# A change to a kernel

A Trainium2 kernel in raw Bass. Each change is traced through the code before it is run; then its result is given, and at the end why.

## The inputs

From the reference program:

~~~python
kernel_name = 'mk_prb_d1_jaxref_r8_664e59'
_drawn_inputs = setup_inputs
def setup_inputs(seed: int=0):
    np.random.seed(seed)
    _w = jnp.asarray
    def _L0_attn_setup():
        import jax, jax.numpy as jnp
        import numpy as np
        ALPHA = 0.99
        EMBED_DIM = 128
        SEQ_LEN = 256
        BATCH = 4
        key = jax.random.key(seed)
        k1, k2, k3 = jax.random.split(key, 3)
        x = jax.random.normal(k1, (BATCH, SEQ_LEN, EMBED_DIM), dtype=jnp.float32)
        scale = 1.0 / np.sqrt(EMBED_DIM)
        W_qkv = jax.random.uniform(k2, (3 * EMBED_DIM, EMBED_DIM), dtype=jnp.float32, minval=-scale, maxval=scale)
        b_qkv = jax.random.uniform(k3, (3 * EMBED_DIM,), dtype=jnp.float32, minval=-scale, maxval=scale)
        return {'x': x, 'W_qkv': W_qkv, 'b_qkv': b_qkv}
    _L0_attn_in = _L0_attn_setup()
    def _L0_ffn_setup():
        import jax, jax.numpy as jnp
        import numpy as np
        B, K, D = (128, 32, 128)
        E = 32
        H = int(D * 0.25)
        def _rsqrt_uniform(key, shape, d):
            bound = d ** (-0.5)
            return jax.random.uniform(key, shape, jnp.float32, -bound, bound)
        key = jax.random.key(seed)
        ks = jax.random.split(key, 7)
        return {'x': jax.random.normal(ks[0], (B, K, D), jnp.float32), 'router_w': _rsqrt_uniform(ks[1], (E, D), D), 'router_b': _rsqrt_uniform(ks[2], (E,), D), 'weights1': _rsqrt_uniform(ks[3], (E, D, H), H), 'bias1': _rsqrt_uniform(ks[4], (E, H), H), 'weights2': _rsqrt_uniform(ks[5], (E, H, D), D), 'bias2': _rsqrt_uniform(ks[6], (E, D), D)}
    _L0_ffn_in = _L0_ffn_setup()
    _d = {'L0_attn_x': _L0_attn_in['x'], 'L0_attn_W_qkv': _L0_attn_in['W_qkv'], 'L0_attn_b_qkv': _L0_attn_in['b_qkv'], 'L0_ffn_router_w': _L0_ffn_in['router_w'], 'L0_ffn_router_b': _L0_ffn_in['router_b'], 'L0_ffn_weights1': _L0_ffn_in['weights1'], 'L0_ffn_bias1': _L0_ffn_in['bias1'], 'L0_ffn_weights2': _L0_ffn_in['weights2'], 'L0_ffn_bias2': _L0_ffn_in['bias2']}
    _x0 = _d['L0_attn_x']
    _d['L0_attn_x'] = jax.random.normal(jax.random.fold_in(jax.random.key(seed), 1), (8, 256, 128), dtype=_x0.dtype)
    del _x0
    return _d
def setup_inputs(seed=0):
    import zlib
    import numpy as np
    out = dict(_drawn_inputs(seed))
    spreads = {}
    factors = {'L0_ffn_bias1': 8.0, 'L0_ffn_bias2': 3.534}
    for name, (base, spread) in spreads.items():
        noise = np.random.default_rng([zlib.crc32(name.encode()), seed]).standard_normal(out[name].shape)
        drawn = base * np.exp(spread * noise) if base else spread * noise
        out[name] = jnp.asarray(drawn.astype(out[name].dtype))
    for name, factor in factors.items():
        out[name] = (out[name] * factor).astype(out[name].dtype)
    return out
~~~

## The kernel

This version passes the check below. Parts that the changes do not touch are left out, as marked.

~~~python
from contextlib import ExitStack
import numpy as np
import concourse.bass as bass
from concourse import mybir
F32 = mybir.dt.float32
F32R = mybir.dt.float32r
BF16 = mybir.dt.bfloat16
ALU = mybir.AluOpType
ACT = mybir.ActivationFunctionType
AX = mybir.AxisListType
P = 128
D = 128
SEQ = 256
BATCH = 8
TOK = BATCH * SEQ
GT = 512
NG = TOK // GT
NT = GT // P
NS = GT // SEQ
E = 32
H = 32
EB = P // H
NB = E // EB
VW = D + E + 1
ALPHA = 0.99
EPS = 1e-5
WARM = 9
QUAD = 4
RP = QUAD
RH = NB
Q = QUAD
BR = 2 * E
HT = NT // 2
W1_ENDS = (QUAD, QUAD + 2, NB)
W2_ENDS = (QUAD, NB)
OFF = float(2.0 ** 120)
LOWEST = float(np.finfo(np.float32).min)
A_ID = 0
A_Q = A_ID + P
A_BQ = A_Q + D
A_BK = A_BQ + 1
A_K = A_BK + 1
A_ROW = A_K + D
A_W = A_ROW + VW
L_ROW = A_W
L_DESC = L_ROW + VW
L_GATE = L_DESC + E
L_B2 = L_GATE + E // QUAD
L_B1 = L_B2 + D
L_UNIT = L_B1 + H
L_W = L_UNIT + NB
S_G = 0
S_W = S_G + D
S_U = S_W + 1
S_C = S_U + 1 + D
def decay_mask():
    j, i = np.arange(P)[:, None], np.arange(SEQ)[None, :]
    decay = np.float32(ALPHA) ** np.maximum(i - j, 0).astype(np.float32)
    return np.where(i >= j, decay / np.float32(np.sqrt(D)), 0).astype(np.float32)
def expert_gates():
    row, col = np.arange(P)[:, None], np.arange(E // QUAD)[None, :]
    own = (col // EB * QUAD + row // E) * EB + col % EB
    return np.where(row % E == own, OFF, -OFF).astype(np.float32)
def wait(eng, sem, value):
    if value > 0:
        eng.wait_ge(sem, value)
def build(nc, x_d, xT_d, small_d, w1_d, weights_d, later_d, out_d):
    with ExitStack() as ctx:
        def sb(name, shape, dt=F32):
            return ctx.enter_context(nc.sbuf_tensor(name, shape, dt))
        def ps(name, shape=(P, GT), dt=F32):
            return ctx.enter_context(nc.psum_tensor(name, list(shape), dt))
        def sem(name):
            return ctx.enter_context(nc.semaphore(name))
        small = sb("small", [P, L_W])
        w1_first = sb("w1_first", [P, QUAD * P])
        weights = sb("weights", [P, (NB - QUAD) * P + NB * D])
        later = sb("later", [P, SEQ + TOK - GT])
        mask = later[:, 0:SEQ]
        ident_bf = sb("ident_bf", [P, P], BF16)
        w1_hi = sb("w1_hi", [P, E * H], F32R)
        w1_lo = sb("w1_lo", [P, E * H], F32R)
        w2_hi = sb("w2_hi", [P, NB * D], F32R)
        w2_lo = sb("w2_lo", [P, NB * D], F32R)
        row_w = small[:, A_ROW:A_W]
        row_b = small[:, L_ROW:L_DESC]
        g_hi = sb("g_hi", [P, D], F32R)
        g_lo = sb("g_lo", [P, D], F32R)
        u_col = sb("u_col", [P, 1])
        lean_b = sb("lean_b", [P, 1])
        bqk = sb("bqk", [P, 1])
        ones = sb("ones", [P, P])
        minus_half = sb("minus_half", [P, NT])
        warm = sb("warm", [P, 1])
        b2_parts = sb("b2_parts", [P, D], F32R)
        b1_hi = sb("b1_hi", [P, H], F32R)
        gate = sb("gate", [P, NB // QUAD, EB, H], F32R)
        unit_hi = sb("unit_hi", [P, NB], F32R)
        unit_rest = sb("unit_rest", [P, NB, 2], F32R)
        rest_out = sb("rest_out", [P, 1])
        rest_back = sb("rest_back", [P, 1])
        x_first = sb("x_first", [P, GT])
        xT_hi = sb("xT_hi", [P, TOK], F32R)
        xT_lo = sb("xT_lo", [P, TOK], F32R)
        route = sb("route", [P, TOK], F32R)
        x_byT = sb("x_byT", [P, TOK])
        attT = sb("attT", [P, TOK])
        outT = sb("outT", [P, TOK])
        stats = sb("stats", [P, NT, 6])
        mv = sb("mv", [P, NT, 2])
        var_eps = sb("var_eps", [P, NT])
# ... lines 112 to 129 left out
        sc0_lo = sb("sc0_lo", [P, NS, SEQ], F32R)
        sc1 = sb("sc1", [P, NS, P])
        hid_hi = sb("hid_hi", [P, RH, GT], F32R)
        hid_lo = sb("hid_lo", [P, RH, GT], F32R)
        ps_hid = [ps(f"ps_hid{i}") for i in range(RP)]
        ps_y = ps("ps_y")
        ps_t = ps("ps_t")
        ps_a = ps("ps_a")
        ps_b = ps("ps_b")
        x0_in, later_in, xT_in = [sem(name) for name in ("x0_in", "later_in", "xT_in")]
        small_in, w1_in, weights_in = [sem(name) for name in ("small_in", "w1_in", "weights_in")]
        out_stored = sem("out_stored")
        ones_ready, half_set, bqk_ready, setup_mm, rowb_ready = [
            sem(name) for name in ("ones_ready", "half_set", "bqk_ready", "setup_mm", "rowb_ready")]
        warm_done = sem("warm_done")
        g_hi_ready, g_lo_ready, roww_ready, u_ready, ident_ready = [
            sem(name) for name in ("g_hi_ready", "g_lo_ready", "roww_ready", "u_ready", "ident_ready")]
        w1_hi_ready, w1_lo_ready, w2_hi_ready, w2_lo_ready = [
            sem(name) for name in ("w1_hi_ready", "w1_lo_ready", "w2_hi_ready", "w2_lo_ready")]
        b2_hi_ready, b2_ready, b1_ready, gate_ready, unit_ready, rest_mm, rest_ready = [
            sem(name) for name in ("b2_hi_ready", "b2_ready", "b1_ready", "gate_ready", "unit_ready",
                                   "rest_mm", "rest_ready")]
        stats_step, eps_ready, rstd_ready, xn_ready = [
            sem(name) for name in ("stats_step", "eps_ready", "rstd_ready", "xn_ready")]
        xT_mm, xT_ready, xT_late_ready, xT_hi_ready, xT_lo_ready = [
            sem(name) for name in ("xT_mm", "xT_ready", "xT_late_ready", "xT_hi_ready", "xT_lo_ready")]
        rows_mm, lean_ready, v_ready, v_hi_ready, v_lo_ready = [
            sem(name) for name in ("rows_mm", "lean_ready", "v_ready", "v_hi_ready", "v_lo_ready")]
        key_mm, key_ready, key_hi_ready, key_lo_ready = [
            sem(name) for name in ("key_mm", "key_ready", "key_hi_ready", "key_lo_ready")]
        argmax_step, onehot_ready, route_mm, route_ready = [
            sem(name) for name in ("argmax_step", "onehot_ready", "route_mm", "route_ready")]
        sc_mm, sc_ready, sc_hi_ready, sc_lo_ready = [
            sem(name) for name in ("sc_mm", "sc_ready", "sc_hi_ready", "sc_lo_ready")]
        att_mm, att_ready, out_ready, half_mm, half_ready = [
            sem(name) for name in ("att_mm", "att_ready", "out_ready", "half_mm", "half_ready")]
        hid_mm, hid_hi_ready, hid_lo_ready, hid_used = [
            sem(name) for name in ("hid_mm", "hid_hi_ready", "hid_lo_ready", "hid_used")]
        last = NG - 1
        def cols(t, n):
            return t[:, bass.ts(n, GT)]
        def x_tile(n, t):
            if n == 0:
                return x_first[:, t * P:(t + 1) * P]
            return later[:, SEQ + (n - 1) * GT + t * P:SEQ + (n - 1) * GT + (t + 1) * P]
        def w1_cols(w):
            if w.stop <= QUAD * P:
                return w1_first[:, w]
            return weights[:, w.start - QUAD * P:w.stop - QUAD * P]
        def w2_cols(w):
            return weights[:, (NB - QUAD) * P + w.start:(NB - QUAD) * P + w.stop]
        def half(t, h):
            return t[:, last * GT + h * GT // 2:last * GT + (h + 1) * GT // 2]
        def last_y(h):
            return (ps_y, ps_a)[h][:, 0:GT // 2]
        def first(h):
            return slice(h * GT // 2, (h + 1) * GT // 2)
        xk_first = [ps_t[:, 0:GT // 2], ps_y[:, 0:GT // 2]]
        set_up, set_up_late = ps_hid[QUAD - 1], ps_hid[QUAD - 2]
        def hid_bank(k):
            return ps_hid[k % RP][:]
        def route_bank(n):
            return ps_y if n == 0 else ps_t
        def piece_of(ends, piece):
            return slice((0, *ends)[piece] * P, ends[piece] * P)
        def pieces_for(ends, b):
            return 1 + sum(b >= end for end in ends)
        block = ctx.enter_context(nc.Block())
        @block.sync
        def _(sp):
            sp.dma_start(x_first[:], x_d).then_inc(x0_in, 16)
            sp.wait_ge(x0_in, 16)
            sp.dma_start(w1_first[:], w1_d).then_inc(w1_in, 16)
            sp.dma_start(weights[:], weights_d).then_inc(weights_in, 16)
            sp.dma_start(later[:], later_d).then_inc(later_in, 16)
            sp.dma_start(x_byT[:], xT_d).then_inc(xT_in, 16)
            for n in range(last):
                sp.wait_ge(out_ready, n + 1)
                sp.dma_start(cols(out_d, n), cols(outT, n)).then_inc(out_stored, 16)
            for h in range(2):
                sp.wait_ge(half_ready, h + 1)
                sp.dma_start(half(out_d, h), half(outT, h)).then_inc(out_stored, 16)
            sp.wait_ge(out_stored, 16 * (NG + 1))
        @block.gpsimd
        def _(pool):
            pool.memset(ones[:], 1.0).then_inc(ones_ready, 1)
            pool.memset(minus_half[:], -0.5).then_inc(half_set, 1)
            def norm_scale(n):
                wait(pool, eps_ready, n + 2)
                pool.tensor_tensor(rstd[:], var_eps[:], minus_half[:], ALU.pow).then_inc(rstd_ready, 1)
            def norm_scale_first(h):
                tiles = slice(h * HT, (h + 1) * HT)
                wait(pool, eps_ready, h + 1)
                pool.tensor_tensor(rstd[:, tiles], var_eps[:, tiles], minus_half[:, tiles],
                                   ALU.pow).then_inc(rstd_ready, 1)
            def split_values(n):
                wait(pool, v_hi_ready, n + 1)
                wait(pool, att_mm, n - 1)
                pool.tensor_tensor(v_lo[n % 2][:], v[n % 2][:, 0:NT:2, :], v_hi[n % 2][:].bitcast(F32),
                                   ALU.subtract).then_inc(v_lo_ready, 1)
            def split_keys(n):
                wait(pool, key_hi_ready, n + 1)
                wait(pool, sc_mm, n)
                pool.tensor_tensor(keyT_lo[:], keyT[:, 0:NT:2, :], keyT_hi[:].bitcast(F32),
                                   ALU.subtract).then_inc(key_lo_ready, 1)
            def split_scores(n):
                wait(pool, sc_hi_ready, n + 1)
                wait(pool, att_mm, n)
                pool.tensor_tensor(sc0_lo[:], sc0[:], sc0_hi[:].bitcast(F32),
                                   ALU.subtract).then_inc(sc_lo_ready, 1)
            def split_w1(piece):
                w = piece_of(W1_ENDS, piece)
                wait(pool, w1_hi_ready, min(piece, 1) + 1)
                pool.tensor_tensor(w1_lo[:, w], w1_cols(w), w1_hi[:, w].bitcast(F32),
                                   ALU.subtract).then_inc(w1_lo_ready, 1)
            def split_w2(piece):
                w = piece_of(W2_ENDS, piece)
                wait(pool, w2_hi_ready, piece + 1)
                pool.tensor_tensor(w2_lo[:, w], w2_cols(w), w2_hi[:, w].bitcast(F32),
                                   ALU.subtract).then_inc(w2_lo_ready, 1)
            pool.wait_ge(half_set, 1)
            norm_scale_first(0)
            norm_scale_first(1)
            split_w1(0)
            pool.wait_ge(gate_ready, 1)
            split_keys(0)
            split_w1(1)
            split_w1(2)
            norm_scale(1)
            pool.wait_ge(xn_ready, 2 * NT)
            split_w2(0)
            split_values(0)
            split_scores(0)
            split_w2(1)
            norm_scale(2)
            split_values(1)
            split_keys(1)
            for g in range(1, NG):
                split_scores(g)
                if g + 2 < NG:
                    norm_scale(g + 2)
                if g < last:
                    split_values(g + 1)
                    split_keys(g + 1)
        @block.scalar
        def _(act):
            def hidden_hi(g, b):
                k = g * NB + b
                wait(act, hid_mm, k + 1)
                wait(act, hid_used, k + 1 - RH)
                act.activation(hid_hi[:, b, :], hid_bank(k), ACT.Relu).then_inc(hid_hi_ready, 1)
            def evacuate_x(n):
                wait(act, xT_mm, n + 2)
                act.activation(xT[n % 2][:], ps_t[:], ACT.Copy).then_inc(xT_ready, 1)
                act.activation(cols(xT_hi, n), ps_t[:], ACT.Copy).then_inc(xT_hi_ready, 1)
            def value_hi(n):
                wait(act, v_ready, 2 * n + 2)
                wait(act, att_mm, n - 1)
                act.activation(v_hi[n % 2][:], v[n % 2][:, 0:NT:2, :], ACT.Copy).then_inc(v_hi_ready, 1)
            def evacuate_keys(n):
                wait(act, key_mm, n + 1)
                wait(act, sc_mm, n)
                wait(act, key_lo_ready, n)
                act.activation(keyT[:], ps_t[:], ACT.Identity, bias=u_col[:]).then_inc(key_ready, 1)
                act.activation(keyT_hi[:], ps_t[:].rearrange("p (t k) -> p t k", t=NT)[:, 0:NT:2, :],
                               ACT.Identity, bias=u_col[:]).then_inc(key_hi_ready, 1)
            def evacuate_route(n):
                wait(act, route_mm, n + 1)
                act.activation(cols(route, n), route_bank(n)[:], ACT.Copy).then_inc(route_ready, 1)
            def scores_hi(n):
                wait(act, sc_ready, n + 1)
                wait(act, att_mm, n)
                act.activation(sc0_hi[:], sc0[:], ACT.Copy).then_inc(sc_hi_ready, 1)
            act.wait_ge(ones_ready, 1)
            act.activation(warm[:], ones[:, 0:1], ACT.Relu).then_inc(warm_done, 1)
            act.wait_ge(warm_done, 1)
            act.dma_start(small[:], small_d).then_inc(small_in, 16)
            act.wait_ge(setup_mm, 1)
            act.activation(row_w[:, D + E:VW], set_up[:, S_W:S_U], ACT.Copy).then_inc(roww_ready, 1)
            act.activation(u_col[:], set_up[:, S_U:S_U + 1], ACT.Copy).then_inc(u_ready, 1)
            act.activation(g_hi[:], set_up[:, 0:D], ACT.Copy).then_inc(g_hi_ready, 1)
            act.wait_ge(xT_mm, 1)
            act.activation(xT[0][:, 0:HT, :], xk_first[0], ACT.Copy).then_inc(xT_ready, 1)
            act.activation(xT_hi[:, first(0)], xk_first[0], ACT.Copy).then_inc(xT_hi_ready, 1)
            act.wait_ge(w1_in, 16)
            w1_early, w1_rest = slice(0, W1_ENDS[0] * P), slice(W1_ENDS[0] * P, E * H)
            act.activation(w1_hi[:, w1_early], w1_cols(w1_early), ACT.Copy).then_inc(w1_hi_ready, 1)
            act.wait_ge(xT_late_ready, 1)
            act.activation(xT_hi[:, first(1)], xk_first[1], ACT.Copy).then_inc(xT_hi_ready, 1)
            act.wait_ge(setup_mm, 2)
            act.activation(lean_b[:], set_up_late[:, 0:1], ACT.Copy).then_inc(rowb_ready, 1)
            act.activation(b1_hi[:], small[:, L_B1:L_UNIT], ACT.Copy).then_inc(b1_ready, 1)
            act.activation(unit_hi[:], small[:, L_UNIT:L_W], ACT.Copy).then_inc(b1_ready, 1)
            act.activation(b2_parts[:], small[:, L_B2:L_B1], ACT.Copy).then_inc(b2_hi_ready, 1)
            act.wait_ge(weights_in, 16)
            act.activation(w1_hi[:, w1_rest], w1_cols(w1_rest), ACT.Copy).then_inc(w1_hi_ready, 1)
            act.wait_ge(u_ready, 1)
            evacuate_keys(0)
            evacuate_route(0)
            w2_early, w2_late = slice(0, W2_ENDS[0] * D), slice(W2_ENDS[0] * D, NB * D)
            act.activation(w2_hi[:, w2_early], w2_cols(w2_early), ACT.Copy).then_inc(w2_hi_ready, 1)
            for g in range(NG):
                n = g + 1
                for b in range(QUAD):
                    hidden_hi(g, b)
                if g == 0:
                    act.activation(w2_hi[:, w2_late], w2_cols(w2_late), ACT.Copy).then_inc(w2_hi_ready, 1)
                    value_hi(0)
                    act.wait_ge(rest_mm, 1)
                    act.activation(rest_out[:], ps_t[:, 0:1], ACT.Copy).then_inc(rest_ready, 1)
                    act.activation(rest_back[:], ps_t[:, 0:1], ACT.Copy, scale=-1.0).then_inc(rest_ready, 1)
                if g < last:
                    evacuate_x(n)
                scores_hi(g)
                for b in range(QUAD, NB):
                    hidden_hi(g, b)
                if g < last:
# ... lines 347 to 350 left out
        def _(dve):
            def hidden_lo(g, b):
                k = g * NB + b
                wait(dve, hid_hi_ready, k + 1)
                dve.scalar_tensor_tensor(hid_lo[:, b, :], hid_bank(k), unit_rest[:, b, 0:1].bitcast(F32),
                                         hid_hi[:, b, :].bitcast(F32), ALU.max, ALU.subtract).then_inc(hid_lo_ready, 1)
            def norm_sums(n):
                for t in range(NT):
                    part = dve.bn_stats(stats[:, t, :], x_tile(n, t))
                part.then_inc(stats_step, 1)
            def norm_moments(n):
                wait(dve, stats_step, 2 * n + 3)
                for t in range(NT):
                    part = dve.bn_aggr(mv[:, t, :], stats[:, t, :])
                part.then_inc(stats_step, 1)
                wait(dve, stats_step, 2 * n + 4)
                wait(dve, rstd_ready, n + 1)
                dve.tensor_scalar(var_eps[:], mv[:, :, 1], EPS, None, ALU.add).then_inc(eps_ready, 1)
            def norm_stats_first(h):
                tiles = range(h * HT, (h + 1) * HT)
                for t in tiles:
                    part = dve.bn_stats(stats[:, t, :], x_tile(0, t))
                part.then_inc(stats_step, 1)
                wait(dve, stats_step, 2 * h + 1)
                for t in tiles:
                    part = dve.bn_aggr(mv[:, t, :], stats[:, t, :])
                part.then_inc(stats_step, 1)
                wait(dve, stats_step, 2 * h + 2)
                dve.tensor_scalar(var_eps[:, tiles.start:tiles.stop], mv[:, tiles.start:tiles.stop, 1], EPS, None,
                                  ALU.add).then_inc(eps_ready, 1)
            def norm_apply(n, tiles=range(NT)):
                wait(dve, rstd_ready, n + 2 if tiles.start == 0 and n > 0 else tiles.stop // HT)
                wait(dve, xT_mm, n + 1 if n > 0 else 0)
                for t in tiles:
                    dve.tensor_scalar(xn[:, t, :], x_tile(n, t),
                                      mv[:, t, 0:1], rstd[:, t:t + 1], ALU.subtract,
                                      ALU.mult).then_inc(xn_ready, 1)
            def split_x(n):
                wait(dve, xT_hi_ready, n + 2)
                dve.tensor_tensor(cols(xT_lo, n), ps_t[:], cols(xT_hi, n).bitcast(F32),
                                  ALU.subtract).then_inc(xT_lo_ready, 1)
            def evacuate_leanings(n):
                wait(dve, rows_mm, 2 * n + 2)
                for k, bank in enumerate((ps_a, ps_b)):
                    dve.tensor_tensor(lean[:, 2 * k:2 * k + 2],
                                      bank[:].rearrange("p (t c) -> p t c", t=2)[:, :, D + E],
                                      lean_b[:].broadcast_to([P, 2]), ALU.add).then_inc(lean_ready, 1)
            def build_gate():
                shape = [P, E // QUAD, H]
                dve.tensor_tensor(gate[:].rearrange("p q e h -> p (q e) h"),
                                  b1_hi[:].bitcast(F32).unsqueeze(1).broadcast_to(shape),
                                  small[:, L_GATE:L_B2].unsqueeze(2).broadcast_to(shape),
                                  ALU.min).then_inc(gate_ready, 1)
            def evacuate_values(n):
                wait(dve, rows_mm, 2 * n + 2)
                wait(dve, att_mm, n - 1)
                wait(dve, v_lo_ready, n - 1)
                for k, bank in enumerate((ps_a, ps_b)):
                    dve.tensor_tensor(v[n % 2][:, 2 * k:2 * k + 2, :],
                                      bank[:].rearrange("p (t c) -> p t c", t=2)[:, :, 0:D],
                                      row_b[:, 0:D].unsqueeze(1).broadcast_to([P, 2, D]),
                                      ALU.add).then_inc(v_ready, 1)
            def top_logits(n, k):
                wait(dve, rows_mm, 2 * n + k + 1)
                for t in (2 * k, 2 * k + 1):
                    bank = (ps_a, ps_b)[k]
                    c = (t % 2) * SEQ + D
                    part = dve.tensor_tensor_reduce(logits[:, t, :], bank[:, c:c + E], row_b[:, D:D + E], 1.0,
                                                    LOWEST, ALU.add, ALU.max, top[:, t:t + 1])
                if k == 1:
                    part.then_inc(argmax_step, 1)
            def rank_top(n):
                wait(dve, argmax_step, 4 * n + 1)
                dve.tensor_tensor(is_top[:], logits[:], top[:].unsqueeze(2).broadcast_to([P, NT, E]),
                                  ALU.is_equal).then_inc(argmax_step, 1)
                wait(dve, argmax_step, 4 * n + 2)
                dve.tensor_tensor(rank[:], is_top[:],
                                  small[:, L_DESC:L_GATE].unsqueeze(1).broadcast_to([P, NT, E]),
                                  ALU.mult).then_inc(argmax_step, 1)
                wait(dve, argmax_step, 4 * n + 3)
                dve.tensor_reduce(top_rank[:], rank[:], AX.X, ALU.max).then_inc(argmax_step, 1)
                wait(dve, argmax_step, 4 * n + 4)
                wait(dve, route_mm, n)
                dve.tensor_tensor(onehot[:], rank[:].unsqueeze(2).broadcast_to([P, NT, Q, E]),
                                  top_rank[:].unsqueeze(2).unsqueeze(3).broadcast_to([P, NT, Q, E]),
                                  ALU.is_equal).then_inc(onehot_ready, 1)
            def mask_scores(n):
# ... lines 438 to 441 left out
                for s in range(NS):
                    dve.scalar_tensor_tensor(sc0[:, s, :], ps_a[:, s * SEQ:(s + 1) * SEQ],
                                             lean[:, 2 * s:2 * s + 1], mask,
                                             ALU.add, ALU.mult)
                for s in range(NS):
                    part = dve.scalar_tensor_tensor(sc1[:, s, :], ps_b[:, s * P:(s + 1) * P],
                                                    lean[:, 2 * s + 1:2 * s + 2], mask[:, 0:P],
                                                    ALU.add, ALU.mult)
                part.then_inc(sc_ready, 1)
            def add_attention(n):
                wait(dve, att_mm, n + 1)
                wait(dve, rest_ready, 2)
                dve.scalar_tensor_tensor(cols(attT, n), ps_t[:], rest_back[:], cols(x_byT, n), ALU.add,
                                         ALU.add).then_inc(att_ready, 1)
            def combine(g):
                wait(dve, att_ready, g + 1)
                wait(dve, hid_used, NB * (g + 1))
                dve.scalar_tensor_tensor(cols(outT, g), ps_y[:], rest_out[:], cols(attT, g), ALU.max,
                                         ALU.add).then_inc(out_ready, 1)
            def combine_half(h):
                if h == 0:
                    wait(dve, att_ready, NG)
                wait(dve, half_mm, h + 1)
                dve.scalar_tensor_tensor(half(outT, h), last_y(h), rest_out[:], half(attT, h), ALU.max,
                                         ALU.add).then_inc(half_ready, 1)
            def split_x_first(h):
                wait(dve, xT_hi_ready, h + 1)
                dve.tensor_tensor(xT_lo[:, first(h)], xk_first[h], xT_hi[:, first(h)].bitcast(F32),
                                  ALU.subtract).then_inc(xT_lo_ready, 1)
            dve.wait_ge(x0_in, 16)
            norm_stats_first(0)
            norm_stats_first(1)
            norm_apply(0, range(0, HT))
            dve.wait_ge(small_in, 16)
            dve.tensor_tensor(bqk[:], small[:, A_BQ:A_BK], small[:, A_BK:A_K], ALU.mult).then_inc(bqk_ready, 1)
            norm_apply(0, range(HT, NT))
            dve.tensor_copy(ident_bf[:], small[:, A_ID:A_Q]).then_inc(ident_ready, 1)
            dve.wait_ge(g_hi_ready, 1)
            dve.tensor_tensor(g_lo[:], set_up[:, 0:D], g_hi[:].bitcast(F32), ALU.subtract).then_inc(g_lo_ready, 1)
            dve.wait_ge(xT_mm, 2)
            dve.tensor_copy(xT[0][:, HT:, :], xk_first[1]).then_inc(xT_late_ready, 1)
            split_x_first(0)
            top_logits(0, 0)
            split_x_first(1)
            top_logits(0, 1)
            rank_top(0)
            dve.wait_ge(b1_ready, 2)
            build_gate()
            dve.tensor_tensor(unit_rest[:], unit_hi[:].bitcast(F32).unsqueeze(2).broadcast_to([P, NB, 2]),
                              small[:, L_UNIT:L_W].unsqueeze(2).broadcast_to([P, NB, 2]),
                              ALU.subtract).then_inc(unit_ready, 1)
            dve.wait_ge(b2_hi_ready, 1)
            low = slice(E, BR)
            dve.tensor_tensor(b2_parts[low, :], small[low, L_B2:L_B1], b2_parts[low, :].bitcast(F32),
                              ALU.subtract).then_inc(b2_ready, 1)
            dve.wait_ge(rowb_ready, 1)
            evacuate_leanings(0)
            evacuate_values(0)
            dve.wait_ge(later_in, 16)
            norm_sums(1)
            dve.wait_ge(unit_ready, 1)
            hidden_lo(0, 0)
            hidden_lo(0, 1)
# ... lines 505 to 507 left out
            norm_apply(1)
            dve.wait_ge(xT_in, 16)
            for g in range(NG):
                n = g + 1
                if g > 0:
                    for b in range(QUAD):
                        hidden_lo(g, b)
                mask_scores(g)
# ... lines 516 to 519 left out
                if g < last:
                    split_x(n)
                hidden_lo(g, QUAD)
                if g < last:
                    top_logits(n, 0)
                    top_logits(n, 1)
                hidden_lo(g, QUAD + 1)
                if g < last:
                    rank_top(n)
                add_attention(g)
                for b in range(QUAD + 2, NB):
                    hidden_lo(g, b)
                if n < last:
                    norm_moments(n + 1)
                if g < last:
                    evacuate_leanings(n)
                    evacuate_values(n)
                if n < last:
                    norm_apply(n + 1)
            combine_half(0)
            combine_half(1)
        @block.tensor
        def _(pe):
            ident = small[:, A_ID:A_Q]
            pieces = [slice(h * GT // 2, (h + 1) * GT // 2) for h in range(2)]
            def hidden(g, b):
                k = g * NB + b
                w = slice(b * P, (b + 1) * P)
                acc = hid_bank(k)
                wait(pe, hid_lo_ready, k + 1 - RP)
                if g > 0 and b == 0:
                    wait(pe, xT_lo_ready, g + 2)
                if g == 0 and b in W1_ENDS:
                    wait(pe, w1_lo_ready, pieces_for(W1_ENDS, b))
                pe.matmul(acc, w1_hi[:, w], cols(xT_hi, g), start=True, stop=False)
                pe.matmul(acc, w1_hi[:, w], cols(xT_lo, g), start=False, stop=False)
                pe.matmul(acc, w1_lo[:, w], cols(xT_hi, g), start=False, stop=False)
            def lead_hidden():
                lead = [(ps_hid[b][:], slice(b * P, (b + 1) * P)) for b in range(QUAD)]
                wait(pe, rowb_ready, 1)
                wait(pe, g_lo_ready, 1)
                for acc, w in lead:
                    pe.matmul(acc, w1_hi[:, w], cols(xT_hi, 0), start=True, stop=False)
                key_products(0)
                for acc, w in lead:
                    pe.matmul(acc, w1_hi[:, w], cols(xT_lo, 0), start=False, stop=False)
                pe.wait_ge(ident_ready, 1)
                spread_route(0)
                wait(pe, w1_lo_ready, 1)
                for acc, w in lead:
                    pe.matmul(acc, w1_lo[:, w], cols(xT_hi, 0), start=False, stop=False)
            def quad_gates(g, q):
                if g == 0 and q == 0:
                    wait(pe, gate_ready, 1)
                    wait(pe, route_ready, 1)
                for i in range(QUAD):
                    rows = slice(i * E, (i + 1) * E)
                    pe.matmul(hid_bank(g * NB + q * QUAD + i), gate[rows, q].rearrange("p e h -> p (e h)"),
                              cols(route, g)[rows], start=False, stop=True).then_inc(hid_mm, 1)
            def rest_product(q):
                if q == 0:
                    wait(pe, unit_ready, 1)
                wait(pe, w2_hi_ready, q + 1)
                for b in range(q * QUAD, (q + 1) * QUAD):
                    part = pe.matmul(ps_t[:, 0:2], w2_hi[:, b * D:(b + 1) * D], unit_rest[:, b, :],
                                     start=b == 0, stop=b == NB - 1)
                if q == 1:
                    part.then_inc(rest_mm, 1)
# ... lines 588 to 623 left out
            def transpose_x(n):
                if n == 1:
                    wait(pe, rest_ready, 2)
                wait(pe, xn_ready, NT * (n + 1))
                for t in range(NT):
                    part = pe.transpose(ps_t[:, t * P:(t + 1) * P], xn[:, t, :], ident)
                part.then_inc(xT_mm, 1)
            def transpose_first(h):
                for t in range(HT):
                    wait(pe, xn_ready, h * HT + t + 1)
                    part = pe.transpose(xk_first[h][:, t * P:(t + 1) * P], xn[:, h * HT + t, :], ident)
                part.then_inc(xT_mm, 1)
            def row_products(n):
                if n == 1:
                    wait(pe, sc_ready, 1)
                wait(pe, xT_ready, n + 1)
                for t in range(NT):
                    if n == 0 and t == HT:
                        wait(pe, xT_late_ready, 1)
                    bank = (ps_a, ps_b)[t // 2]
                    part = pe.matmul(bank[:, (t % 2) * SEQ:(t % 2) * SEQ + VW], xT[n % 2][:, t, :], row_w,
                                     start=True, stop=True)
                    if t % 2 == 1:
                        part.then_inc(rows_mm, 1)
            def spread_route(n):
                if n == 0:
                    wait(pe, onehot_ready, 1)
                wait(pe, att_ready, n)
                for t in range(NT):
                    part = pe.matmul(route_bank(n)[:, t * P:(t + 1) * P],
                                     onehot[:, t].rearrange("p q e -> p (q e)"), ident_bf[:],
                                     start=True, stop=True)
                part.then_inc(route_mm, 1)
            def key_products(n):
                if n == 0:
                    wait(pe, xT_lo_ready, 2)
                else:
                    wait(pe, route_ready, n + 1)
                pe.matmul(ps_t[:], g_hi[:], cols(xT_hi, n), start=True, stop=False)
                pe.matmul(ps_t[:], g_hi[:], cols(xT_lo, n), start=False, stop=False)
                pe.matmul(ps_t[:], g_lo[:], cols(xT_hi, n), start=False, stop=True).then_inc(key_mm, 1)
            def score_products(n):
                wait(pe, key_lo_ready, n + 1)
                wait(pe, v_ready, 2 * n + 2)
                for s in range(NS):
                    xs_hi = xT_hi[:, n * GT + s * SEQ:n * GT + (s + 1) * SEQ]
                    xs_lo = xT_lo[:, n * GT + s * SEQ:n * GT + (s + 1) * SEQ]
                    acc = ps_a[:, s * SEQ:(s + 1) * SEQ]
                    pe.matmul(acc, keyT_hi[:, s, :], xs_hi, start=True, stop=False)
                    pe.matmul(acc, keyT_hi[:, s, :], xs_lo, start=False, stop=False)
                    pe.matmul(acc, keyT_lo[:, s, :], xs_hi, start=False, stop=True)
                for s in range(NS):
                    part = pe.matmul(ps_b[:, s * P:(s + 1) * P], keyT[:, 2 * s + 1, :], xT[n % 2][:, 2 * s + 1, :],
                                     start=True, stop=True)
                part.then_inc(sc_mm, 1)
            def attention_products(n):
                if n < last:
                    wait(pe, xT_lo_ready, n + 3)
                wait(pe, sc_lo_ready, n + 1)
                for s in range(NS):
                    acc = ps_t[:, s * SEQ:(s + 1) * SEQ]
                    pe.matmul(acc, v_hi[n % 2][:, s, :], sc0_hi[:, s, :], start=True, stop=False)
                    pe.matmul(acc, v_hi[n % 2][:, s, :], sc0_lo[:, s, :], start=False, stop=False)
                    pe.matmul(acc, v_lo[n % 2][:, s, :], sc0_hi[:, s, :], start=False, stop=False)
                    part = pe.matmul(ps_t[:, s * SEQ + P:(s + 1) * SEQ], v[n % 2][:, 2 * s + 1, :], sc1[:, s, :],
                                     start=False, stop=True)
                part.then_inc(att_mm, 1)
            def keep_warm(count):
                for _ in range(count):
                    pe.matmul(ps_hid[0][:, 0:P], ones[:], ones[:], start=True, stop=True)
            pe.wait_ge(ones_ready, 1)
            keep_warm(WARM)
            pe.wait_ge(small_in, 16)
            wq, wk = small[:, A_Q:A_BQ], small[:, A_K:A_ROW]
            pe.matmul(set_up[:, S_G:S_U], wk, small[:, A_Q:A_BK], start=True, stop=True)
            pe.matmul(set_up[:, S_U:S_C], wq, small[:, A_BK:A_ROW], start=True, stop=True).then_inc(setup_mm, 1)
            transpose_first(0)
            pe.wait_ge(bqk_ready, 1)
            pe.matmul(set_up_late[:, 0:1], ones[:], bqk[:], start=True, stop=True).then_inc(setup_mm, 1)
            keep_warm(1)
            transpose_first(1)
            pe.wait_ge(roww_ready, 1)
            row_products(0)
            lead_hidden()
            quad_gates(0, 0)
            for g in range(NG):
# ... lines 710 to 743 left out
                if g < last:
# ... lines 745 to 750 left out
                    quad_gates(n, 0)
            for b in range(QUAD, NB):
                last_output(b)
def kernel(L0_attn_x, L0_attn_W_qkv, L0_attn_b_qkv, L0_ffn_router_w, L0_ffn_router_b,
           L0_ffn_weights1, L0_ffn_bias1, L0_ffn_weights2, L0_ffn_bias2):
    import concourse.bacc as bacc
    from concourse.bass_utils import run_bass_kernel_spmd
    xs, w, b = np.asarray(L0_attn_x), np.asarray(L0_attn_W_qkv), np.asarray(L0_attn_b_qkv)
    wq, wk, wv = w[0:D], w[D:2 * D], w[2 * D:]
    rows_w = np.concatenate([wv.T, np.asarray(L0_ffn_router_w).T, np.zeros((D, 1), np.float32)], axis=1)
    rows_b = np.concatenate([b[2 * D:], np.asarray(L0_ffn_router_b), np.zeros(1, np.float32)])
    b2 = np.zeros((P, D), np.float32)
    b2[0:BR] = np.concatenate([np.asarray(L0_ffn_bias2)] * 2)
    b1 = np.asarray(L0_ffn_bias1)
    ranks = np.broadcast_to((E - np.arange(E)).astype(np.float32), (P, E))
    x_rows = xs.reshape(TOK // P, P, D).transpose(1, 0, 2).reshape(P, TOK)
    w1 = np.asarray(L0_ffn_weights1).transpose(1, 0, 2).reshape(D, E * H)
    w2 = np.asarray(L0_ffn_weights2).reshape(NB, P, D).transpose(1, 0, 2).reshape(P, NB * D)
    data = {
        "in_x": x_rows[:, 0:GT],
        "in_xT": xs.reshape(TOK, D).T,
        "in_small": np.concatenate([np.eye(P, dtype=np.float32), wq, b[0:D, None], b[D:2 * D, None], wk, rows_w,
                                    np.broadcast_to(rows_b, (P, VW)), ranks, expert_gates(), b2,
                                    np.concatenate([b1] * Q), b1.reshape(NB, P).T], axis=1),
        "in_w1": w1[:, 0:QUAD * P],
        "in_weights": np.concatenate([w1[:, QUAD * P:], w2], axis=1),
        "in_later": np.concatenate([decay_mask(), x_rows[:, GT:]], axis=1),
    }
    data = {k: np.ascontiguousarray(v) for k, v in data.items()}
    nc = bacc.Bacc("TRN2", target_bir_lowering=False, num_devices=1)
    aps = [nc.dram_tensor(k, v.shape, mybir.dt.from_np(v.dtype), kind="ExternalInput").ap()
           for k, v in data.items()]
    out = nc.dram_tensor("outT_d", (P, TOK), F32, kind="ExternalOutput").ap()
    build(nc, *aps, out)
    got = run_bass_kernel_spmd(nc, [data], core_ids=[0]).results[0]["outT_d"]
    return got.T.reshape(BATCH, SEQ, D)
~~~

## The check

Each version is built for the chip and then run in the instruction-level simulator with its race detector on. The run must end, and the outputs must be finite and agree with the reference within bounds. A version can fail by a data race, a semaphore race, a deadlock, NaN or inf, wrong values, a read of memory that it has not written, or a refusal by the build. The simulator fills memory that was never written with NaN and refuses most reads of bytes that still belong to an earlier tile.

## Change 1, to the kernel above

~~~diff
--- before.py
+++ after.py
@@ -35,14 +35,14 @@
 W2_ENDS = (QUAD, NB)
 OFF = float(2.0 ** 120)
 LOWEST = float(np.finfo(np.float32).min)
-A_ID = 0
+A_ID = GT
 A_Q = A_ID + P
 A_BQ = A_Q + D
 A_BK = A_BQ + 1
 A_K = A_BK + 1
 A_ROW = A_K + D
 A_W = A_ROW + VW
-L_ROW = A_W
+L_ROW = QUAD * P
 L_DESC = L_ROW + VW
 L_GATE = L_DESC + E
 L_B2 = L_GATE + E // QUAD
@@ -64,7 +64,7 @@
 def wait(eng, sem, value):
     if value > 0:
         eng.wait_ge(sem, value)
-def build(nc, x_d, xT_d, small_d, w1_d, weights_d, later_d, out_d):
+def build(nc, first_d, second_d, weights_d, later_d, xT_d, out_d):
     with ExitStack() as ctx:
         def sb(name, shape, dt=F32):
             return ctx.enter_context(nc.sbuf_tensor(name, shape, dt))
@@ -72,8 +72,8 @@
             return ctx.enter_context(nc.psum_tensor(name, list(shape), dt))
         def sem(name):
             return ctx.enter_context(nc.semaphore(name))
-        small = sb("small", [P, L_W])
-        w1_first = sb("w1_first", [P, QUAD * P])
+        first_in = sb("first_in", [P, A_W])
+        second = sb("second", [P, L_W])
         weights = sb("weights", [P, (NB - QUAD) * P + NB * D])
         later = sb("later", [P, SEQ + TOK - GT])
         mask = later[:, 0:SEQ]
@@ -82,8 +82,8 @@
         w1_lo = sb("w1_lo", [P, E * H], F32R)
         w2_hi = sb("w2_hi", [P, NB * D], F32R)
         w2_lo = sb("w2_lo", [P, NB * D], F32R)
-        row_w = small[:, A_ROW:A_W]
-        row_b = small[:, L_ROW:L_DESC]
+        row_w = first_in[:, A_ROW:A_W]
+        row_b = second[:, L_ROW:L_DESC]
         g_hi = sb("g_hi", [P, D], F32R)
         g_lo = sb("g_lo", [P, D], F32R)
         u_col = sb("u_col", [P, 1])
@@ -99,7 +99,6 @@
         unit_rest = sb("unit_rest", [P, NB, 2], F32R)
         rest_out = sb("rest_out", [P, 1])
         rest_back = sb("rest_back", [P, 1])
-        x_first = sb("x_first", [P, GT])
         xT_hi = sb("xT_hi", [P, TOK], F32R)
         xT_lo = sb("xT_lo", [P, TOK], F32R)
         route = sb("route", [P, TOK], F32R)
@@ -137,7 +136,7 @@
         ps_a = ps("ps_a")
         ps_b = ps("ps_b")
         x0_in, later_in, xT_in = [sem(name) for name in ("x0_in", "later_in", "xT_in")]
-        small_in, w1_in, weights_in = [sem(name) for name in ("small_in", "w1_in", "weights_in")]
+        w1_in, weights_in = [sem(name) for name in ("w1_in", "weights_in")]
         out_stored = sem("out_stored")
         ones_ready, half_set, bqk_ready, setup_mm, rowb_ready = [
             sem(name) for name in ("ones_ready", "half_set", "bqk_ready", "setup_mm", "rowb_ready")]
@@ -170,11 +169,11 @@
             return t[:, bass.ts(n, GT)]
         def x_tile(n, t):
             if n == 0:
-                return x_first[:, t * P:(t + 1) * P]
+                return first_in[:, t * P:(t + 1) * P]
             return later[:, SEQ + (n - 1) * GT + t * P:SEQ + (n - 1) * GT + (t + 1) * P]
         def w1_cols(w):
             if w.stop <= QUAD * P:
-                return w1_first[:, w]
+                return second[:, w]
             return weights[:, w.start - QUAD * P:w.stop - QUAD * P]
         def w2_cols(w):
             return weights[:, (NB - QUAD) * P + w.start:(NB - QUAD) * P + w.stop]
@@ -197,9 +196,8 @@
         block = ctx.enter_context(nc.Block())
         @block.sync
         def _(sp):
-            sp.dma_start(x_first[:], x_d).then_inc(x0_in, 16)
+            sp.dma_start(first_in[:], first_d).then_inc(x0_in, 16)
             sp.wait_ge(x0_in, 16)
-            sp.dma_start(w1_first[:], w1_d).then_inc(w1_in, 16)
             sp.dma_start(weights[:], weights_d).then_inc(weights_in, 16)
             sp.dma_start(later[:], later_d).then_inc(later_in, 16)
             sp.dma_start(x_byT[:], xT_d).then_inc(xT_in, 16)
@@ -303,7 +301,7 @@
             act.wait_ge(ones_ready, 1)
             act.activation(warm[:], ones[:, 0:1], ACT.Relu).then_inc(warm_done, 1)
             act.wait_ge(warm_done, 1)
-            act.dma_start(small[:], small_d).then_inc(small_in, 16)
+            act.dma_start(second[:], second_d).then_inc(w1_in, 16)
             act.wait_ge(setup_mm, 1)
             act.activation(row_w[:, D + E:VW], set_up[:, S_W:S_U], ACT.Copy).then_inc(roww_ready, 1)
             act.activation(u_col[:], set_up[:, S_U:S_U + 1], ACT.Copy).then_inc(u_ready, 1)
@@ -318,9 +316,9 @@
             act.activation(xT_hi[:, first(1)], xk_first[1], ACT.Copy).then_inc(xT_hi_ready, 1)
             act.wait_ge(setup_mm, 2)
             act.activation(lean_b[:], set_up_late[:, 0:1], ACT.Copy).then_inc(rowb_ready, 1)
-            act.activation(b1_hi[:], small[:, L_B1:L_UNIT], ACT.Copy).then_inc(b1_ready, 1)
-            act.activation(unit_hi[:], small[:, L_UNIT:L_W], ACT.Copy).then_inc(b1_ready, 1)
-            act.activation(b2_parts[:], small[:, L_B2:L_B1], ACT.Copy).then_inc(b2_hi_ready, 1)
+            act.activation(b1_hi[:], second[:, L_B1:L_UNIT], ACT.Copy).then_inc(b1_ready, 1)
+            act.activation(unit_hi[:], second[:, L_UNIT:L_W], ACT.Copy).then_inc(b1_ready, 1)
+            act.activation(b2_parts[:], second[:, L_B2:L_B1], ACT.Copy).then_inc(b2_hi_ready, 1)
             act.wait_ge(weights_in, 16)
             act.activation(w1_hi[:, w1_rest], w1_cols(w1_rest), ACT.Copy).then_inc(w1_hi_ready, 1)
             act.wait_ge(u_ready, 1)
@@ -399,7 +397,7 @@
                 shape = [P, E // QUAD, H]
                 dve.tensor_tensor(gate[:].rearrange("p q e h -> p (q e) h"),
                                   b1_hi[:].bitcast(F32).unsqueeze(1).broadcast_to(shape),
-                                  small[:, L_GATE:L_B2].unsqueeze(2).broadcast_to(shape),
+                                  second[:, L_GATE:L_B2].unsqueeze(2).broadcast_to(shape),
                                   ALU.min).then_inc(gate_ready, 1)
             def evacuate_values(n):
                 wait(dve, rows_mm, 2 * n + 2)
@@ -425,7 +423,7 @@
                                   ALU.is_equal).then_inc(argmax_step, 1)
                 wait(dve, argmax_step, 4 * n + 2)
                 dve.tensor_tensor(rank[:], is_top[:],
-                                  small[:, L_DESC:L_GATE].unsqueeze(1).broadcast_to([P, NT, E]),
+                                  second[:, L_DESC:L_GATE].unsqueeze(1).broadcast_to([P, NT, E]),
                                   ALU.mult).then_inc(argmax_step, 1)
                 wait(dve, argmax_step, 4 * n + 3)
                 dve.tensor_reduce(top_rank[:], rank[:], AX.X, ALU.max).then_inc(argmax_step, 1)
@@ -472,10 +470,10 @@
             norm_stats_first(0)
             norm_stats_first(1)
             norm_apply(0, range(0, HT))
-            dve.wait_ge(small_in, 16)
-            dve.tensor_tensor(bqk[:], small[:, A_BQ:A_BK], small[:, A_BK:A_K], ALU.mult).then_inc(bqk_ready, 1)
+            dve.wait_ge(x0_in, 16)
+            dve.tensor_tensor(bqk[:], first_in[:, A_BQ:A_BK], first_in[:, A_BK:A_K], ALU.mult).then_inc(bqk_ready, 1)
             norm_apply(0, range(HT, NT))
-            dve.tensor_copy(ident_bf[:], small[:, A_ID:A_Q]).then_inc(ident_ready, 1)
+            dve.tensor_copy(ident_bf[:], first_in[:, A_ID:A_Q]).then_inc(ident_ready, 1)
             dve.wait_ge(g_hi_ready, 1)
             dve.tensor_tensor(g_lo[:], set_up[:, 0:D], g_hi[:].bitcast(F32), ALU.subtract).then_inc(g_lo_ready, 1)
             dve.wait_ge(xT_mm, 2)
@@ -488,11 +486,11 @@
             dve.wait_ge(b1_ready, 2)
             build_gate()
             dve.tensor_tensor(unit_rest[:], unit_hi[:].bitcast(F32).unsqueeze(2).broadcast_to([P, NB, 2]),
-                              small[:, L_UNIT:L_W].unsqueeze(2).broadcast_to([P, NB, 2]),
+                              second[:, L_UNIT:L_W].unsqueeze(2).broadcast_to([P, NB, 2]),
                               ALU.subtract).then_inc(unit_ready, 1)
             dve.wait_ge(b2_hi_ready, 1)
             low = slice(E, BR)
-            dve.tensor_tensor(b2_parts[low, :], small[low, L_B2:L_B1], b2_parts[low, :].bitcast(F32),
+            dve.tensor_tensor(b2_parts[low, :], second[low, L_B2:L_B1], b2_parts[low, :].bitcast(F32),
                               ALU.subtract).then_inc(b2_ready, 1)
             dve.wait_ge(rowb_ready, 1)
             evacuate_leanings(0)
@@ -540,7 +538,7 @@
             combine_half(1)
         @block.tensor
         def _(pe):
-            ident = small[:, A_ID:A_Q]
+            ident = first_in[:, A_ID:A_Q]
             pieces = [slice(h * GT // 2, (h + 1) * GT // 2) for h in range(2)]
             def hidden(g, b):
                 k = g * NB + b
@@ -693,10 +691,10 @@
                     pe.matmul(ps_hid[0][:, 0:P], ones[:], ones[:], start=True, stop=True)
             pe.wait_ge(ones_ready, 1)
             keep_warm(WARM)
-            pe.wait_ge(small_in, 16)
-            wq, wk = small[:, A_Q:A_BQ], small[:, A_K:A_ROW]
-            pe.matmul(set_up[:, S_G:S_U], wk, small[:, A_Q:A_BK], start=True, stop=True)
-            pe.matmul(set_up[:, S_U:S_C], wq, small[:, A_BK:A_ROW], start=True, stop=True).then_inc(setup_mm, 1)
+            pe.wait_ge(x0_in, 16)
+            wq, wk = first_in[:, A_Q:A_BQ], first_in[:, A_K:A_ROW]
+            pe.matmul(set_up[:, S_G:S_U], wk, first_in[:, A_Q:A_BK], start=True, stop=True)
+            pe.matmul(set_up[:, S_U:S_C], wq, first_in[:, A_BK:A_ROW], start=True, stop=True).then_inc(setup_mm, 1)
             transpose_first(0)
             pe.wait_ge(bqk_ready, 1)
             pe.matmul(set_up_late[:, 0:1], ones[:], bqk[:], start=True, stop=True).then_inc(setup_mm, 1)
@@ -767,14 +765,13 @@
     w1 = np.asarray(L0_ffn_weights1).transpose(1, 0, 2).reshape(D, E * H)
     w2 = np.asarray(L0_ffn_weights2).reshape(NB, P, D).transpose(1, 0, 2).reshape(P, NB * D)
     data = {
-        "in_x": x_rows[:, 0:GT],
-        "in_xT": xs.reshape(TOK, D).T,
-        "in_small": np.concatenate([np.eye(P, dtype=np.float32), wq, b[0:D, None], b[D:2 * D, None], wk, rows_w,
-                                    np.broadcast_to(rows_b, (P, VW)), ranks, expert_gates(), b2,
-                                    np.concatenate([b1] * Q), b1.reshape(NB, P).T], axis=1),
-        "in_w1": w1[:, 0:QUAD * P],
+        "in_first": np.concatenate([x_rows[:, 0:GT], np.eye(P, dtype=np.float32), wq, b[0:D, None],
+                                    b[D:2 * D, None], wk, rows_w], axis=1),
+        "in_second": np.concatenate([w1[:, 0:QUAD * P], np.broadcast_to(rows_b, (P, VW)), ranks, expert_gates(),
+                                     b2, np.concatenate([b1] * Q), b1.reshape(NB, P).T], axis=1),
         "in_weights": np.concatenate([w1[:, QUAD * P:], w2], axis=1),
         "in_later": np.concatenate([decay_mask(), x_rows[:, GT:]], axis=1),
+        "in_xT": xs.reshape(TOK, D).T,
     }
     data = {k: np.ascontiguousarray(v) for k, v in data.items()}
     nc = bacc.Bacc("TRN2", target_bir_lowering=False, num_devices=1)
~~~

### Trace

1. The hunks, in order.
 - Constants: `A_ID` becomes `GT` = 512, and `L_ROW` becomes `QUAD * P` = 512.
 - Signature of `build`: new argument names and order.
 - SBUF: `small`, `w1_first` and `x_first` go; `first_in` `[P, A_W]` and `second` `[P, L_W]` come. `row_w` is in `first_in`, `row_b` in `second`.
 - Semaphores: `small_in` goes.
 - `x_tile(0, t)` reads `first_in`; `w1_cols` reads `second` for the first 512 columns.
 - Sync: one first load, `first_in` on `x0_in`; the `w1_first` load goes.
 - Scalar: its load is now `second`, raising `w1_in`; `b1_hi`, `unit_hi`, `b2_parts` read `second`.
 - Vector: gate, ranks, `unit_rest`, `b2_parts` read `second`; `bqk` and `ident_bf` read `first_in`; `wait_ge(small_in, 16)` becomes `wait_ge(x0_in, 16)`.
 - Tensor: `ident`, `wq`, `wk` come from `first_in`, behind `x0_in`.
 - Host: packing and dict order.

2. Column arithmetic. `A_Q` = 640, `A_BQ` = 768, `A_BK` = 769, `A_K` = 770, `A_ROW` = 898, and `A_W` = 898 + 161 = 1059. Host `in_first`: 512 + 128 + 128 + 1 + 1 + 128 + 161 = 1059, in the same order. `L_DESC` = 673, `L_GATE` = 705, `L_B2` = 713, `L_B1` = 841, `L_UNIT` = 873, `L_W` = 881. Host `in_second`: 512 + 161 + 32 + 8 + 128 + 32 + 8 = 881. Both layouts match.

3. Argument order. The dict yields first, second, weights, later, xT, which is the order of `build(nc, first_d, second_d, weights_d, later_d, xT_d, out_d)`. No tensor lands in another's place.

4. Space. Before: 916 + 512 + 512 = 1940 fp32 columns. After: 1059 + 881 = 1940. No growth.

5. Do all readers of `first_in` follow its load? Vector waits `x0_in` at its start, before `norm_stats_first(0)`; the second wait on it is redundant and met at once. Tensor waits `x0_in` >= 16 before the setup products. Scalar's write `row_w[:, D + E:VW]` hits column 1058 after `setup_mm` >= 1, which follows Tensor's `x0_in` wait, so it cannot be overwritten by the load. `row_products(0)` reads `row_w` after `roww_ready`. The setup products read columns 640 to 898 only, short of 1058. All of this closes.

6. Semaphore totals. `w1_in` is raised only by the Scalar-queue load and `x0_in` only by the sync load, 16 each. The Trainium skill's DMA page says only the full count of 16 means the data has landed; each wait is for 16. No sharing, no ambiguous wait, and no cycle: the `second` load needs only `warm_done`, and that needs `ones_ready`.

7. Scalar readers of `second`. `act.wait_ge(w1_in, 16)` stands before `act.activation(w1_hi[:, w1_early], ...)`, and the reads for `b1_hi`, `unit_hi` and `b2_parts` follow in the same program. Closed. Gpsimd's `split_w1(0)` waits `w1_hi_ready` >= 1, whose increment comes from an instruction behind that wait. Closed.

8. Vector readers of `second` need a chain back to `w1_in`, since Vector has no direct wait on it. In order, the stream is: `g_lo`, `wait_ge(xT_mm, 2)`, the copy to `xT[0]`, `split_x_first(0)`, `top_logits(0, 0)`, `split_x_first(1)`, `top_logits(0, 1)`, `rank_top(0)`, then `b1_ready` and `build_gate()`.
 - `split_x_first(1)` waits `xT_hi_ready` >= 2. The second increment comes from the activation on `xk_first[1]`, placed after the `w1_in` wait. So `top_logits(0, 1)`, `rank_top(0)` (columns 673 to 705) and everything later are covered.
 - `b1_ready` >= 2 and `b2_hi_ready` also come after it.

9. That leaves `top_logits(0, 0)`, one place earlier. It reads `row_b[:, D:D + E]`, which is `second[:, 640:672]`, for t = 0 and 1. Is it ordered after the `second` load? Every wait before it on Vector, traced back:
 - `x0_in` >= 16: the other load.
 - `rstd_ready` 1 and 2: Gpsimd, from `eps_ready`, from Vector, and from `half_set`. No `w1_in`.
 - `g_hi_ready` >= 1: Scalar, after `setup_mm` >= 1 and before its `w1_in` wait.
 - `xT_mm` >= 2: Tensor transposes behind `xn_ready`, `bqk_ready` and `x0_in`. No `w1_in`.
 - `xT_hi_ready` >= 1 in `split_x_first(0)`: the first increment is the activation on `xk_first[0]`, which stands before `act.wait_ge(w1_in, 16)`.
 - `rows_mm` >= 1 inside `top_logits`: Tensor's `row_products(0)` for t = 0, 1, behind `roww_ready` and `xT_ready` >= 1. Both increments are placed before Scalar's `w1_in` wait.

10. Could Scalar's issue of the load order it? Issuing is program order on Scalar, but the Trainium skill's DMA page makes the completion semaphore the only ordering for landed data, so `g_hi_ready` or `roww_ready` shows at most that the load was issued. The old code had `dve.wait_ge(small_in, 16)` on Vector ahead of this read, when `row_b` lived in `small`; replacing it with `x0_in` follows the `bqk` operands but not `row_b`.

11. What form does this take? The load of `second` (451,072 bytes) starts early, near the kernel's start, while the read comes after the `first_in` load, eight statistics operations, Gpsimd powers, setup products and transposes. So the bytes have probably landed when the read runs. The unordered pair is there on every schedule: DMA write of `second[:, 640:672]` against Vector read of it, which a race detector reports regardless of timing.

12. Remaining places. `evacuate_values(0)` reads `row_b` after `b2_hi_ready`: ordered. Tensor never reads `second` directly in the printed lines; `lead_hidden` reads `w1_hi` after `rowb_ready`, which follows the early `w1_hi` activation on Scalar. The left-out Tensor lines are not changed by the diff.

13. Weighing. Layouts, argument order, space and counts hold. One fault remains and is certain: `top_logits(0, 0)` reads `second` with no chain to `w1_in`. The forecast is a data race.

Verdict before the run: it fails with a data race (chance of passing: 4 in 100).

### Result

The version failed with a data race.

~~~text
RaceCondition: Single-core race (core 0)
READ(second) without proper synchronization with prior op WRITE(second) that updates w1_in to 16, but this READ only waited on w1_in >= 0. The prior op is SDMA packets on HWDGE queue of Activation (qActDynamicHW) engines 0,1,2,3,4,5,6,7,8,9,10,11,12,13,14,15 (#0 on engine 0).
Prior Instruction I-132 : ACT DMACopy wait:S[warm_done]>=1 out=[dt.float32@second_set:[[881, 128], [1, 881]]] in=[dt.float32@in_second_set:[[881, 128], [1, 881]]] queue=qActDynamicHW mode=Copy oob_is_err=True cce_op=AluOpType.bypass single_packet=False ant_dge_precooked=True  update:S[w1_in]+=16
Current Instruction I-334 : DVE TENSOR_TENSOR_REDUCE_ADD_MAX wait:S[rows_mm]>=1 out=[dt.float32@logits_set:[[128, 128], [1, 32]], dt.float32@top_set:[[4, 128], [1, 1]]] in=[dt.float32@ps_a_set+128:[[512, 128], [1, 32]], dt.float32@second_set+640:[[881, 128], [1, 32]], -340282346638528860000000000000000000000, 1] isa_opcode=174 verify=True op_name=TENSOR_TENSOR_REDUCE_ADD_MAX rd1_en=True subdim=0 shape=CustomDveShape.TTSS imm2=0.0 row=1 perf_max=0 stateful=False 
~~~

## Trying a fix

Step 9 found this fault: the message's READ(second) is I-334 on Vector, `top_logits(0, 0)` at `second_set+640`, holding only rows_mm >= 1, while the WRITE is load I-132, which raises w1_in to 16. A repair can give Vector a wait on w1_in at 16 before that read.

~~~diff
--- before.py
+++ after.py
@@ -480,4 +480,5 @@
             dve.tensor_copy(xT[0][:, HT:, :], xk_first[1]).then_inc(xT_late_ready, 1)
             split_x_first(0)
+            dve.wait_ge(w1_in, 16)
             top_logits(0, 0)
             split_x_first(1)
~~~

The full count of `w1_in` now precedes Vector's first read of `second`, and all later Vector reads follow it in program order. No cycle arises: the load needs only `warm_done`, which needs `ones_ready`. Nothing else raises `w1_in`, and no space is added. The remaining risk is a second fault that the first report hid, perhaps in left-out lines; the printed readers of both packed tensors trace back to their loads, so passing is very likely. Chance of passing: 95 in 100.

The patched version passed the check.

The run confirms that one Vector wait for `w1_in` at 16 before `top_logits(0, 0)` clears the race and exposes no other fault; the patched version was not run on a chip. The patch cures the fault and gives up no part of the change. The wait adds only the order that this read needs. Put in place of the second `x0_in` wait, it would also hold back `bqk` and the Vector work between it and `top_logits(0, 0)`, which need no data from `second`.

## Why change 1 failed

The rule that decides the case is from the Trainium skill's DMA page: only the completion semaphore's full count shows that a load's data has landed. Before the change `row_b` lay in `small`, and `dve.wait_ge(small_in, 16)` protected the read; the `x0_in` wait that replaced it covers only `first_in`. A chip has no ordering here either: a late load would give wrong router biases. Whether it would be late was not run.

The trace in hindsight. The forecast of a data race was right. Step 9 decided it by tracing the Vector waits before `top_logits(0, 0)` to their sources. Its list is not every wait, as it says: it leaves out the `stats_step` waits in `norm_stats_first`, which only Vector raises and which bring no order after the load. In the same way, step 8 fixed the limit by showing that `split_x_first(1)` covers everything later. Recounted, the widths 1059 and 881, the sum 1940 and the 451,072 bytes hold. Step 11's view that the bytes have "probably landed" is a guess about timing that no run measured; the failing run settles only that the checker reports the race. The patched version passed with the layouts, argument order and space that steps 2 to 4 closed left as they were.

To carry over. When inputs are repacked into fewer loads, list every reader of each moved column range and trace its engine's earlier waits to the completion semaphore of the load that now brings those bytes. A wait renamed for the operands beside it may also have covered a later read that moved to another load.
